# Spreading the remaining decay units and the ternary weight work over the key-only prologue steps of Scalar, Vector and Tensor

A Trainium2 kernel in raw Bass, reviewed for correctness before it was run.

## The reference

~~~python
import numpy as np
import jax
import jax.numpy as jnp
def _softmax(x, axis=-1):
    return jax.nn.softmax(x, axis=axis)
def _gelu(x):
    return jax.nn.gelu(x, approximate=True)
def _silu(x):
    return jax.nn.silu(x)
def _sigmoid(x):
    return jax.nn.sigmoid(x)
def _layernorm(x, axis=-1, eps=1e-05):
    m = jnp.mean(x, axis=axis, keepdims=True)
    v = jnp.var(x, axis=axis, keepdims=True)
    return (x - m) / jnp.sqrt(v + eps)
def _scatter_add(tgt, idx, src, axis=0):
    return tgt.at[idx].add(src)
def _segment_sum(src, seg, n):
    return jax.ops.segment_sum(src, seg, n)
kernel_name = 'mk_decoder_preln_d1_seqx_r8_18fdbc'
def setup_inputs(seed: int=0):
    np.random.seed(seed)
    _w = jnp.asarray
    def _rec_inputs():
        import jax
        import jax.numpy as jnp
        _rk = jax.random.key(seed)
        x = 7.22e-05 + 1 * jax.random.normal(jax.random.fold_in(_rk, 1), (64, 64, 256), jnp.float32)
        _lenS = 64 - jax.random.randint(jax.random.fold_in(_rk, 7), (64,), 0, max(1, 64 // 4) + 1, jnp.int32)
        _lenS2 = 64 - jax.random.randint(jax.random.fold_in(_rk, 8), (64,), 0, max(1, 64 // 4) + 1, jnp.int32)
        _ctx_512P = jax.random.normal(jax.random.fold_in(_rk, 11), (64, 16, 64), jnp.float32)
        _ctx_512c = jax.random.dirichlet(jax.random.fold_in(_rk, 511), 0.3 * jnp.ones((16,), jnp.float32), (64, 64))
        _ctx_512t = jnp.einsum('bsk,bkd->bsd', _ctx_512c, _ctx_512P)
        _ctx_512t = _ctx_512t * jax.lax.rsqrt(jnp.mean(jnp.square(_ctx_512t)) + 1e-12) * 0.953939
        ctx_512 = -0.000514642 + 1.00011 * (_ctx_512t + 0.3 * jax.random.normal(jax.random.fold_in(_rk, 611), (64, 64, 64), jnp.float32))
        return (x, ctx_512)
    x, ctx_512 = _rec_inputs()
    def _L0_attn_setup():
        import jax, jax.numpy as jnp
        import numpy as np
        H = 256
        HK = 16
        HV = 32
        DK = 128
        DV = 128
        KC = 4
        VE = HV // HK * DV
        B, T = (1, 64)
        def _causal_conv_silu(x, w, b):
            t = x.shape[1]
            kk = w.shape[1]
            xp = jnp.pad(x, ((0, 0), (kk - 1, 0), (0, 0)))
            y = b
            for j in range(kk):
                y = y + w[:, j] * xp[:, j:j + t, :]
            return jax.nn.silu(y)
        def _l2norm(x):
            return x / jnp.maximum(jnp.linalg.norm(x, axis=-1, keepdims=True), 1e-12)
        def _reference_tuple_inner(x, Wq, Wk, Wv, Wo, Wa, Wb, qcw, qcb, kcw, kcb, vcw, vcb):
            b, t, _ = x.shape
            q = _causal_conv_silu(x @ Wq, qcw, qcb).reshape(b, t, HK, DK)
            k = _causal_conv_silu(x @ Wk, kcw, kcb).reshape(b, t, HK, DK)
            v = _causal_conv_silu(x @ Wv, vcw, vcb).reshape(b, t, HK, VE)
            q = _l2norm(q)
            k = _l2norm(k)
            alpha = jax.nn.sigmoid(x @ Wa)
            beta = jax.nn.sigmoid(x @ Wb)
            state0 = jnp.zeros((b, HK, DK, VE), x.dtype)
            def step(state, inp):
                qt, kt, vt, at, bt = inp
                state = state * at[:, :, None, None]
                err = vt - jnp.einsum('bhkv,bhk->bhv', state, kt)
                state = state + bt[:, :, None, None] * jnp.einsum('bhk,bhv->bhkv', kt, err)
                ot = jnp.einsum('bhkv,bhk->bhv', state, qt)
                return (state, ot)
            xs = (q.transpose(1, 0, 2, 3), k.transpose(1, 0, 2, 3), v.transpose(1, 0, 2, 3), alpha.transpose(1, 0, 2), beta.transpose(1, 0, 2))
            state, outs = jax.lax.scan(step, state0, xs)
            out = outs.transpose(1, 0, 2, 3).reshape(b, t, HV * DV) @ Wo
            return (out, state)
        key = jax.random.key(seed)
        ks = jax.random.split(key, 13)
        s = 0.02
        def p(k, shape):
            return jax.random.normal(k, shape, jnp.float32) * s
        return {'x': jax.random.normal(ks[0], (B, T, H), jnp.float32), 'Wq': p(ks[1], (H, HK * DK)), 'Wk': p(ks[2], (H, HK * DK)), 'Wv': p(ks[3], (H, HV * DV)), 'Wo': p(ks[4], (HV * DV, H)), 'Wa': p(ks[5], (H, HK)), 'Wb': p(ks[6], (H, HK)), 'qcw': p(ks[7], (HK * DK, KC)), 'qcb': p(ks[8], (HK * DK,)), 'kcw': p(ks[9], (HK * DK, KC)), 'kcb': p(ks[10], (HK * DK,)), 'vcw': p(ks[11], (HV * DV, KC)), 'vcb': p(ks[12], (HV * DV,))}
    _L0_attn_all = _L0_attn_setup()
    _L0_attn_in = {k: v for k, v in _L0_attn_all.items() if k in ('Wq', 'Wk', 'Wv', 'Wo', 'Wa', 'Wb', 'qcw', 'qcb', 'kcw', 'kcb', 'vcw', 'vcb')}
    del _L0_attn_all
    def _L0_xattn_setup():
        import jax, jax.numpy as jnp
        import numpy as np
        B, S, E = (2, 256, 256)
        QH, KVH = (32, 8)
        D = E // QH
        G = QH // KVH
        DROPOUT = 1.0
        key = jax.random.key(seed)
        k1, k2, k3 = jax.random.split(key, 3)
        q = jax.random.normal(k1, (B, S, E), dtype=jnp.float32)
        k = jax.random.normal(k2, (B, S, E // G), dtype=jnp.float32)
        v = jax.random.normal(k3, (B, S, E // G), dtype=jnp.float32)
        return {'q': q, 'k': k, 'v': v}
    _L0_xattn_all = _L0_xattn_setup()
    _L0_xattn_in = {k: v for k, v in _L0_xattn_all.items() if k in ()}
    del _L0_xattn_all
    def _L0_ffn_setup():
        import jax, jax.numpy as jnp
        import numpy as np
        EPS = 1e-08
        def _bit_quant(w):
            scale = jnp.maximum(jnp.mean(jnp.abs(w)), EPS)
            w_ternary = jnp.clip(jnp.round(w / scale), -1.0, 1.0)
            return w + jax.lax.stop_gradient(w_ternary - w)
        key = jax.random.key(seed)
        k = jax.random.split(key, 5)
        emb, dff = (256, 1024)
        B, S = (4, 256)
        x = jax.random.normal(k[0], (B, S, emb), dtype=jnp.float32)
        w1 = jax.random.normal(k[1], (dff, emb), dtype=jnp.float32) * 0.02
        b1 = jax.random.normal(k[2], (dff,), dtype=jnp.float32) * 0.02
        w2 = jax.random.normal(k[3], (emb, dff), dtype=jnp.float32) * 0.02
        b2 = jax.random.normal(k[4], (emb,), dtype=jnp.float32) * 0.02
        return {'x': x, 'w1': w1, 'b1': b1, 'w2': w2, 'b2': b2}
    _L0_ffn_all = _L0_ffn_setup()
    _L0_ffn_in = {k: v for k, v in _L0_ffn_all.items() if k in ('w1', 'b1', 'w2', 'b2')}
    del _L0_ffn_all
    return {'x': x, 'ctx_512': ctx_512, 'L0_attn_Wq': _L0_attn_in['Wq'], 'L0_attn_Wk': _L0_attn_in['Wk'], 'L0_attn_Wv': _L0_attn_in['Wv'], 'L0_attn_Wo': _L0_attn_in['Wo'], 'L0_attn_Wa': _L0_attn_in['Wa'], 'L0_attn_Wb': _L0_attn_in['Wb'], 'L0_attn_qcw': _L0_attn_in['qcw'], 'L0_attn_qcb': _L0_attn_in['qcb'], 'L0_attn_kcw': _L0_attn_in['kcw'], 'L0_attn_kcb': _L0_attn_in['kcb'], 'L0_attn_vcw': _L0_attn_in['vcw'], 'L0_attn_vcb': _L0_attn_in['vcb'], 'L0_ffn_w1': _L0_ffn_in['w1'], 'L0_ffn_b1': _L0_ffn_in['b1'], 'L0_ffn_w2': _L0_ffn_in['w2'], 'L0_ffn_b2': _L0_ffn_in['b2']}
def reference(x, ctx_512, L0_attn_Wq, L0_attn_Wk, L0_attn_Wv, L0_attn_Wo, L0_attn_Wa, L0_attn_Wb, L0_attn_qcw, L0_attn_qcb, L0_attn_kcw, L0_attn_kcb, L0_attn_vcw, L0_attn_vcb, L0_ffn_w1, L0_ffn_b1, L0_ffn_w2, L0_ffn_b2):
    import jax
    import jax.numpy as jnp
    def _L0_attn_ref(x, Wq, Wk, Wv, Wo, Wa, Wb, qcw, qcb, kcw, kcb, vcw, vcb):
        import jax, jax.numpy as jnp
        import numpy as np
        H = 256
        HK = 16
        HV = 32
        DK = 128
        DV = 128
        KC = 4
        VE = HV // HK * DV
        B, T = (1, 64)
        def _causal_conv_silu(x, w, b):
            t = x.shape[1]
            kk = w.shape[1]
            xp = jnp.pad(x, ((0, 0), (kk - 1, 0), (0, 0)))
            y = b
            for j in range(kk):
                y = y + w[:, j] * xp[:, j:j + t, :]
            return jax.nn.silu(y)
        def _l2norm(x):
            return x / jnp.maximum(jnp.linalg.norm(x, axis=-1, keepdims=True), 1e-12)
        def _reference_tuple_inner(x, Wq, Wk, Wv, Wo, Wa, Wb, qcw, qcb, kcw, kcb, vcw, vcb):
            b, t, _ = x.shape
            q = _causal_conv_silu(x @ Wq, qcw, qcb).reshape(b, t, HK, DK)
            k = _causal_conv_silu(x @ Wk, kcw, kcb).reshape(b, t, HK, DK)
            v = _causal_conv_silu(x @ Wv, vcw, vcb).reshape(b, t, HK, VE)
            q = _l2norm(q)
            k = _l2norm(k)
            alpha = jax.nn.sigmoid(x @ Wa)
            beta = jax.nn.sigmoid(x @ Wb)
            state0 = jnp.zeros((b, HK, DK, VE), x.dtype)
            def step(state, inp):
                qt, kt, vt, at, bt = inp
                state = state * at[:, :, None, None]
                err = vt - jnp.einsum('bhkv,bhk->bhv', state, kt)
                state = state + bt[:, :, None, None] * jnp.einsum('bhk,bhv->bhkv', kt, err)
                ot = jnp.einsum('bhkv,bhk->bhv', state, qt)
                return (state, ot)
            xs = (q.transpose(1, 0, 2, 3), k.transpose(1, 0, 2, 3), v.transpose(1, 0, 2, 3), alpha.transpose(1, 0, 2), beta.transpose(1, 0, 2))
            state, outs = jax.lax.scan(step, state0, xs)
            out = outs.transpose(1, 0, 2, 3).reshape(b, t, HV * DV) @ Wo
            return (out, state)
        return _reference_tuple_inner(x, Wq, Wk, Wv, Wo, Wa, Wb, qcw, qcb, kcw, kcb, vcw, vcb)[0]
    def _L0_xattn_ref(q, k, v):
        import jax, jax.numpy as jnp
        import numpy as np
        B, S, E = (2, 256, 256)
        QH, KVH = (32, 8)
        D = E // QH
        G = QH // KVH
        DROPOUT = 1.0
        b, s, _ = q.shape
        qh = q.reshape(b, s, KVH, G, D).transpose(0, 2, 3, 1, 4)
        kh = k.reshape(b, s, KVH, D).transpose(0, 2, 1, 3)
        vh = v.reshape(b, s, KVH, D).transpose(0, 2, 1, 3)
        scale = 1.0 / jnp.sqrt(jnp.float32(D))
        scores = jnp.einsum('bkgsd,bktd->bkgst', qh, kh) * scale
        attn = jax.nn.softmax(scores, axis=-1) / DROPOUT
        out = jnp.einsum('bkgst,bktd->bkgsd', attn, vh)
        return out.transpose(0, 3, 1, 2, 4).reshape(b, s, E)
    def _L0_ffn_ref(x, w1, b1, w2, b2):
        import jax, jax.numpy as jnp
        import numpy as np
        EPS = 1e-08
        def _bit_quant(w):
            scale = jnp.maximum(jnp.mean(jnp.abs(w)), EPS)
            w_ternary = jnp.clip(jnp.round(w / scale), -1.0, 1.0)
            return w + jax.lax.stop_gradient(w_ternary - w)
        w1q = _bit_quant(w1)
        w2q = _bit_quant(w2)
        h = jnp.einsum('bsd,fd->bsf', x, w1q) + b1
        h = jax.nn.gelu(h, approximate=False)
        return jnp.einsum('bsf,df->bsd', h, w2q) + b2
    x = x + _L0_attn_ref(_layernorm(x, axis=-1), L0_attn_Wq, L0_attn_Wk, L0_attn_Wv, L0_attn_Wo, L0_attn_Wa, L0_attn_Wb, L0_attn_qcw, L0_attn_qcb, L0_attn_kcw, L0_attn_kcb, L0_attn_vcw, L0_attn_vcb)
    x = x + _L0_xattn_ref(_layernorm(x, axis=-1), ctx_512, ctx_512)
    x = x + _L0_ffn_ref(_layernorm(x, axis=-1), L0_ffn_w1, L0_ffn_b1, L0_ffn_w2, L0_ffn_b2)
    return x
_drawn_inputs = setup_inputs
def setup_inputs(seed=0):
    import zlib
    import numpy as np
    out = dict(_drawn_inputs(seed))
    spreads = {}
    factors = {'L0_attn_Wq': 8.0,
     'L0_attn_Wk': 8.0,
     'L0_attn_Wv': 8.0,
     'L0_attn_Wo': 8.0,
     'L0_attn_Wa': 8.0,
     'L0_attn_Wb': 8.0,
     'L0_attn_qcw': 8.0,
     'L0_attn_qcb': 8.0,
     'L0_attn_kcw': 8.0,
     'L0_attn_kcb': 8.0,
     'L0_attn_vcw': 8.0,
     'L0_attn_vcb': 8.0,
     'L0_ffn_b1': 38.045,
     'L0_ffn_b2': 64.0}
    for name, (base, spread) in spreads.items():
        noise = np.random.default_rng([zlib.crc32(name.encode()), seed]).standard_normal(out[name].shape)
        drawn = base * np.exp(spread * noise) if base else spread * noise
        out[name] = jnp.asarray(drawn.astype(out[name].dtype))
    for name, factor in factors.items():
        out[name] = (out[name] * factor).astype(out[name].dtype)
    return out
~~~

## The kernel before

This version deadlocked:

~~~text
DeadlockException: Deadlock detected!
simulate(): machine quiescent with 6 timeline(s) still parked — deadlock:
  core 0 I-11734: parked on SemWait { wait: SyncWait { sync_type: semaphore, id: 192, ant_name: Some("pg_done"), wait_mode: sem_ge_imm, wait_value: Some(4), wait_reg: None }, receive_overhead_ns: 12 }
  core 0 I-170: parked on SemWait { wait: SyncWait { sync_type: semaphore, id: 164, ant_name: Some("dec_exp"), wait_mode: sem_ge_imm, wait_value: Some(6), wait_reg: None }, receive_overhead_ns: 0 }
  core 0 I-2262: parked on SemWait { wait: SyncWait { sync_type: semaphore, id: 214, ant_name: Some("qs_mm"), wait_mode: sem_ge_imm, wait_value: Some(4), wait_reg: None }, receive_overhead_ns: 35 }
  core 0 I-2264: parked on DeviceAcquire { device: Engine { engine: Pool, component: WAIT_STAGE }, role: OTHER, parts: DeviceParts { mask: 65535, mode: 0 } }
  core 0 I-4064: parked on SemWait { wait: SyncWait { sync_type: semaphore, id: 189, ant_name: Some("conv3"), wait_mode: sem_ge_imm, wait_value: Some(13), wait_reg: None }, receive_overhead_ns: 4 }
  core 0 I-7669: parked on SemWait { wait: SyncWait { sync_type: semaphore, id: 123, ant_name: Some("ld_eq0"), wait_mode: sem_ge_imm, wait_value: Some(33), wait_reg: None }, receive_overhead_ns: 11 }
  The program has branches, so an instruction said to be still to come may never run.
[cut]
~~~

Parts that the change does not touch are left out, as marked.

~~~python
from contextlib import ExitStack
import numpy as np
import concourse.bass as bass
from concourse import mybir
ALU = mybir.AluOpType
ACT = mybir.ActivationFunctionType
F32 = mybir.dt.float32
F16 = mybir.dt.float16
AX_X = mybir.AxisListType.X
ds = bass.ds
P = 128
T = 64
E = 256
NB = 64
GT = 512
G = NB * T // GT
NP = GT // P
NH = 16
DK = 128
CD = 64
F = 1024
FB = F // P
WS = 64.0
D8 = 8
BL = 32
AHEAD = 4
NHEADS = G * NH
LOOPS = G - 2
JCUT = [0, 0, 7, 14, 21, 28, 31]
LANE_OPS = 8 + 2 * (BL - 1) + 3
WCOL = (256, 384, 0, 128)
COEF = (10, 15, 0, 5)
C_ID, C_LE, C_UTC, C_MQ = 0, 128, 256, 320
C_REP = 384
C_GM = C_REP + 256
NCST = C_GM + 4
# ... lines 37 to 50 left out
def build(nc, x, ctxT, ctxR, wall, wo, wab, cw, w1, b1, w2, b2, cst, out):
    ctx = ExitStack()
    with ctx:
        def sb(name, shape, dt=F32):
            return ctx.enter_context(nc.sbuf_tensor(name, shape, dt))
        def sem(name):
            return ctx.enter_context(nc.semaphore(name))
        WH = sb("WH", [P, 2, NH * 512], F16)
        WL = sb("WL", [P, 2, NH * 512], F16)
        WOS = sb("WOS", [P, 2, 2 * NH, E], F16)
        SCR = sb("SCR", [P, 8192])
        CST = sb("CST", [P, NCST])
        CW = sb("CW", [P, NH, 20])
        AB32 = sb("AB32", [P, 2, 32])
        ABH = sb("ABH", [P, 2, 32], F16)
        ABL = sb("ABL", [P, 2, 32], F16)
# ... lines 67 to 70 left out
        XP = sb("XP", [P, 2, NP, E])
        XN = sb("XN", [P, 2, NP, E])
        XB = sb("XB", [P, 2, 4, GT], F16)
        IDH = sb("IDH", [P, P], F16)
        MASKN = sb("MASKN", [P, 8, T], F16)
        XV = sb("XV", [P, 4, GT], F16)
        XK = sb("XK", [P, 4, GT], F16)
        STT6 = sb("STT6", [P, 2, NP, 6])
        MV = sb("MV", [P, 2, NP, 2])
        RSTD = sb("RSTD", [P, 2, NP])
        VE = sb("VE", [P, 2, NP])
        MHALF = sb("MHALF", [P, BL])
        PHALF = sb("PHALF", [P, BL])
        MONE = sb("MONE", [P, BL])
        Y = sb("Y", [P, 4, GT])
        KQ = sb("KQ", [P, 2, 2, GT])
        SQ = sb("SQ", [P, GT])
        NEG = sb("NEG", [P, NP, BL])
        U0S = sb("U0S", [P, NP, T])
        M = sb("M", [P, 2, NP, T])
        KN = sb("KN", [P, 2, BL])
        BLN = sb("BLN", [P, BL])
        QL = sb("QL", [P, BL])
        KD = sb("KD", [P, BL])
        RI = sb("RI", [P, BL])
        KNL = sb("KNL", [P, BL])
        QNL = sb("QNL", [P, BL])
        ONES = sb("ONES", [P, BL])
        VB = sb("VB", [P, 64, 2, 9])
        MX = sb("MX", [P, 2, 8])
        SMALL = sb("SMALL", [P, 8])
        def dram(name, shape, dt=F32):
            return nc.dram_tensor(name, shape, dt).ap()
        NBAT = G * 2
        XHD = dram("XHD", [G, P, 4, GT], F16)
        EQD = dram("EQD", [G, P, NH, 256])
        BED = dram("BED", [P, G * 64])
        PGD = dram("PGD", [NBAT, P, 8, 512])
        QSD = dram("QSD", [NBAT, 8, NP, P])
        ED = dram("ED", [NBAT, P, BL * BL])
        KND = dram("KND", [NBAT, P, BL])
        QND = dram("QND", [NBAT, P, BL])
# ... lines 113 to 115 left out
        V = XN[:, 0].rearrange("p a e -> p (a e)").rearrange("p (b t) -> p b t", t=GT)
        VHL = XN[:, 0].rearrange("p a e -> p (a e)").bitcast(F16).rearrange("p (k b t) -> p k b t", k=2, t=GT)
        VW = XN[:, 1]
        ZG = XV[:, :, :].rearrange("p c t -> p (c t)").bitcast(F32).rearrange("p (n h) -> p n h", h=32)
        XKF = XK[:, :, :].rearrange("p c t -> p (c t)").bitcast(F32)
        LA = M[:, :, :, :].rearrange("p k a t -> p (k a t)").rearrange("p (n h) -> p n h", h=NH)
        BEA = XKF[:, 512:1024].rearrange("p (g h a) -> p g h a", g=G, a=NP)
        XVF = XV[:, :, :].rearrange("p c t -> p (c t)").bitcast(F32)
        WRAW = [KQ[:, :, :, :].rearrange("p s k t -> p (s k t)"), XP[:, :, :, :].rearrange("p s a e -> p (s a e)")]
        EQB = [XN[:, i].rearrange("p a e -> p (a e)").rearrange("p (h t) -> p h t", t=T) for i in range(2)]
        RHQ = [XB[:, i].rearrange("p c t -> p (c t)").bitcast(F32).rearrange("p (h t) -> p h t", t=T) for i in range(2)]
        TERN = Y[:, 0:2, :].rearrange("p b t -> p (b t)")
        GEX = Y[:, 0:2, :].rearrange("p k (n h) -> p k n h", h=NH)
        LTA = Y[:, 2, :].rearrange("p (n h) -> p n h", h=NH)
        LTM = Y[:, 3, :].rearrange("p (n h) -> p n h", h=NH)
        LP = scr(0, 1024).rearrange("p (j i) -> p j i", j=BL)
        LPD = scr(0, 1024 + BL + 1)[:, 0:BL * (BL + 1)].rearrange("p (j i) -> p j i", j=BL)[:, :, 0]
        LY = scr(1024, 1024).rearrange("p (j i) -> p j i", j=BL)
        LYD = scr(1024, 1024 + BL + 1)[:, 0:BL * (BL + 1)].rearrange("p (j i) -> p j i", j=BL)[:, :, 0]
        LT_ = scr(2048, 1024)
        PGK = [scr(3072 + 512 * i, 512) for i in range(2)]
        PGV = [scr(4096 + 512 * i, 512).rearrange("p (a k t) -> p a k t", a=NP, k=2) for i in range(2)]
        PGVF = [scr(4096 + 512 * i, 512) for i in range(2)]
        EN = [scr(5120 + 512 * i, 512).rearrange("p (l t) -> p l t", t=T) for i in range(2)]
        T1 = [scr(6144 + 512 * i, 512).rearrange("p (l t) -> p l t", t=T) for i in range(2)]
        EQM = [scr(7168 + 256 * i, 256) for i in range(2)]
        QS = [scr(7680 + 128 * i, 128) for i in range(2)]
        WHF, WLF = [w[:, :, :].rearrange("p c n -> p (c n)").bitcast(F32) for w in (WH, WL)]
        WOF = WOS[:, :, :, :].rearrange("p k n e -> p (k n e)").bitcast(F32)
        KG = [f.rearrange("p (c b g t) -> p c b g t", c=2, b=8, g=4) for f in (scr(0, 4096), WLF[:, 0:4096])]
        ES = [WLF[:, 4096 + 512 * n:4608 + 512 * n] for n in range(8)]
        PT = [WHF[:, 512 * n:512 * n + 512].rearrange("p (q s) -> p q s", q=4) for n in range(8)]
        HH = WHF[:, 4096:6144].bitcast(F16).rearrange("p (f t) -> p f t", f=FB)
        HL = WHF[:, 6144:8192].bitcast(F16).rearrange("p (f t) -> p f t", f=FB)
        H = WOF[:, 0:4096].rearrange("p (f t) -> p f t", f=FB)
        XC = [WOF[:, 4096 + 1024 * n:5120 + 1024 * n].rearrange("p (a e) -> p a e", e=E) for n in range(3)]
        VBS = [VB, scr(4096, 1152).rearrange("p (n g d) -> p n g d", g=2, d=9)]
        VTS = [XVF[:, 512 * n:512 * n + 512].rearrange("p (b c) -> p b c", c=CD) for n in range(2)]
        QT = [KQ[:, n] for n in range(2)]
        RS = U0S[:, 0, 0:32]
        OB = M[:, 0].rearrange("p a t -> p (a t)").rearrange("p (n d) -> p n d", d=D8)
        ident = CST[:, C_ID:C_ID + 128]
        BANK = [ctx.enter_context(nc.psum_tensor(f"PS{i}", [P, GT], F32)) for i in range(8)]
        PJ = BANK[0:4]
        CH, VWB = BANK[4], BANK[5]
        AC = BANK[6:8]
# ... lines 162 to 165 left out
        SCB, TRB, PVB = BANK[0:2], BANK[2:4], BANK[4:6]
# ... lines 167 to 178 left out
        S = {n: sem(n) for n in names}
        LW = [S[f"ld_w{n}"] for n in range(4)]
# ... lines 181 to 202 left out
        def exists(h):
            return h is not None and (not isinstance(h[0], int) or 0 <= h[0] * NH + h[1] < NHEADS)
        def after(h, n):
            return not isinstance(h[0], int) or h[0] * NH + h[1] >= n
        DECB = [BANK[0:2], BANK[5:7]]
        UNITS = G * NP
        FIRST = NP
        AT_STEP = [1] * 8 + [2] * 10 + [0, 0]
        def units_of(v, k):
            if v is not None:
                return range(0)
            n0 = FIRST + sum(AT_STEP[:k[1]])
            return range(n0, n0 + AT_STEP[k[1]])
        def begins(v):
            return v is not None and isinstance(v[0], int) and v[0] * NH + v[1] == 0
        def schedule(eng, step):
            for k in range(NH + AHEAD):
# ... lines 220 to 230 left out
        def _(sp):
# ... lines 232 to 370 left out
            def keep(g):
                sp.wait_ge(S["xa_done"], at(g * 2 + 2))
                sp.nop(nofuse=True)
                sp.dma_start(X1D[ds(g, 1)].rearrange("o p n e -> (o p) n e"), XP[:, 0]).then_inc(S["st_x1"], 16)
            def stored_eq(units):
                for s in range(2):
                    sp.wait_ge(S[f"st_eq{s}"], at(8 * units))
            sp.wait_ge(S["zero_e"], at(2))
            stored_eq(NP)
# ... lines 380 to 383 left out
            def step(v, k):
                ph = k[1] % 8
                if ph == 1 and exists(back(k, 17)):
                    sp.wait_ge(S["st_le"], batches(back(k, 17), 48, 48))
                    sp.nop(nofuse=True)
                if v is None and k[1] == NH - 1:
                    stored_eq(2 * NP)
                if v is None and k[1] == 11:
                    sp.wait_ge(S["tern_done"], 7)
                    sp.dma_start(WRAW[1], w2).then_inc(S["ld_tern2"], 16)
                if v is None and k[1] == NH + AHEAD - 1:
                    stored_eq(UNITS)
                    load_values((0, 0))
# ... lines 397 to 406 left out
                if begins(v):
                    sp.wait_ge(S["tern_done"], 11)
                for n in units_of(v, k):
                    store_eq(n)
                if exists(back(k, 1)):
# ... lines 412 to 594 left out
        def _(act):
            start_counts(act, "act")
            A_ = nc.scalar
# ... lines 598 to 618 left out
            A_.activation(LTA, GEX[:, 0], ACT.Ln).then_inc(S["gate_s"], 1)
            def exponents(n):
                s = n % 2
                act.wait_ge(S["dec_mm"], at(n + 1))
# ... lines 623 to 627 left out
            for n in range(FIRST):
                exponents(n)
            def tap(h, b):
                act.wait_ge(S[f"proj{b}"], heads(h, 1, 1))
# ... lines 632 to 636 left out
                A_.activation(Y[:, b, :], PJ[b][:, :], ACT.Identity, scale=CW[:, h[1] % NH, cw0 + 3:cw0 + 4],
                              bias=CW[:, h[1] % NH, cw0 + 4:cw0 + 5]).then_inc(S[f"tap{b}"], 1)
            def silu_v(v, b):
                act.wait_ge(S[f"conv{b}"], heads(v, 3, 3))
                act.wait_ge(S["vw_mm"], heads(v, 2))
                A_.activation(VHL[:, 0, b, :], Y[:, b, :], ACT.Silu)
                A_.activation(Y[:, b, :], Y[:, b, :], ACT.Silu).then_inc(S[f"silu{b}"], 1)
            def silu_kq(k, b):
                act.wait_ge(S[f"conv{b}"], heads(k, 3, 3))
                if after(k, 2):
                    act.wait_ge(S["gr_mm"], heads(back(k)))
                    act.wait_ge(S["sq"], heads(back(k)))
                A_.activation(KQ[:, k[1] % 2, 3 - b, :], Y[:, b, :], ACT.Silu).then_inc(S[f"silu{b}"], 1)
            def values(w, half):
                g, off = w
                kn = (off // 8) % 2
                act.wait_ge(S["vw_mm"], heads(w, 2, half + 1))
                act.wait_ge(S["out_mm"], heads(w))
                act.wait_ge(S[f"ld_kn{kn}"], groups(w, 64, 64))
                for i in range(2):
                    a = 2 * half + i
                    l = 4 * (off % 8) + a
                    ins = A_.activation(VW[:, a, :], VWB[:, E * i:E * i + E], ACT.Copy, scale=KN[:, kn, l:l + 1])
                ins.then_inc(S["vw_ev"], 1)
            def inverse_parts(v):
                act.wait_ge(S["nu_mm"], heads(v, 1, 1))
                act.wait_ge(S["h_mm"], heads(v))
                A_.activation(NEG[:, :, :], psN, ACT.Copy, scale=-1.0)
                A_.activation(U0S[:, :, :], psU, ACT.Copy).then_inc(S["n_ev"], 1)
            def query_sums(k):
                s = k[1] % 2
                act.wait_ge(S["qs_mm"], heads(k, 1, 1))
                act.wait_ge(S[f"st_qs{s}"], pairs(k, 16))
                A_.activation(QS[s], psQ, ACT.Copy).then_inc(S["qs_ev"], 1)
            def step(v, k):
                w, kp, kq = (None if v is None else back(v)), back(k), back(k, 2)
                if begins(v):
                    for s in range(2):
                        act.wait_ge(S[f"st_eq{s}"], at(8 * UNITS))
                if exists(kp):
                    silu_kq(kp, 2)
                if exists(v):
                    tap(v, 0)
                if exists(w):
                    values(w, 0)
                if exists(kp):
                    silu_kq(kp, 3)
                if exists(v):
                    inverse_parts(v)
                if exists(kq):
                    query_sums(kq)
                if exists(v):
                    tap(v, 1)
                    silu_v(v, 0)
                if exists(w):
                    values(w, 1)
                if exists(k):
                    tap(k, 2)
                if exists(v):
                    silu_v(v, 1)
                if exists(k):
                    tap(k, 3)
            schedule(act, step)
            def queries(i):
                for c in range(2):
                    act.wait_ge(S["tr_a"], at(2 * i + c + 1))
                    if i >= 2:
                        act.wait_ge(S["sc_mm"], at(8 * i - 8))
                    A_.activation(QT[i % 2][:, c, :], TRB[c][:, :], ACT.Copy).then_inc(S["qt_done"], 1)
            def ffn_rows(i):
                for c in range(2):
                    act.wait_ge(S["tr_b"], at(2 * i + c + 1))
                    act.wait_ge(S["f1_mm"], at(FB * i))
                    A_.activation(XB[:, 0, c, :], TRB[c][:, :], ACT.Copy).then_inc(S["xh2"], 1)
            def exponentials(i, u):
                for j in range(2):
                    n = 16 * i + 2 * u + j
                    act.wait_ge(S["sub_done"], at(n + 1))
                    A_.activation(ES[n % 8], ES[n % 8], ACT.Exp, scale=float(D8) ** -0.5).then_inc(S["exp_done"], 1)
            def transposed(i, u):
                for j in range(2):
                    n = 16 * i + 2 * u + j
                    act.wait_ge(S["pt_mm"], at(n + 1))
                    act.wait_ge(S["pv_mm"], at(4 * i + u // 2 - 1))
                    A_.activation(PT[n % 8], TRB[j][:, :].rearrange("p (q s) -> p q s", q=4), ACT.Copy).then_inc(S["pt_done"], 1)
            def gelus(i):
                for f in range(FB):
                    act.wait_ge(S["f1_mm"], at(FB * i + f + 1))
                    act.wait_ge(S["hl_done"], at(FB * (i - 1) + f + 1 if i else 0))
                    A_.activation(H[:, f, :], TRB[f % 2][:, :], ACT.Gelu, bias=B1[:, f:f + 1]).then_inc(S["gelu_done"], 1)
            queries(0)
            for i in range(G):
                for u in range(8):
                    if u == 3 and i:
                        gelus(i - 1)
                    if u == 7 and i + 1 < G:
                        queries(i + 1)
                    exponentials(i, u)
                    transposed(i, u)
                    if u == 1 and i:
                        ffn_rows(i - 1)
            ffn_rows(G - 1)
            gelus(G - 1)
        @block.vector
        def _(dve):
            start_counts(dve, "dve")
            V_ = nc.vector
            dve.wait_ge(S["ld_const"], 80)
            V_.tensor_copy(ABH[:, :, :], AB32[:, :, :]).then_inc(S["conv_scaled"], 1)
            cwv = CW[:, :, :].rearrange("p h (b n) -> p (h b) n", n=5)[:, :, 0:4]
            V_.tensor_scalar(cwv, cwv, 1.0 / WS, None, ALU.mult).then_inc(S["conv_scaled"], 1)
            dve.wait_ge(S["conv_scaled"], 2)
            V_.tensor_tensor(ABL[:, :, :], AB32[:, :, :], ABH[:, :, :], ALU.subtract).then_inc(S["conv_scaled"], 1)
            V_.tensor_copy(IDH[:, :], ident).then_inc(S["conv_scaled"], 1)
            V_.tensor_scalar(MASKN[:, :, :], CST[:, C_MQ:C_MQ + 64][:, None, :].broadcast_to([P, 8, T]), 500.0, -500.0,
                             ALU.mult, ALU.add).then_inc(S["conv_scaled"], 1)
            def pair_stats(done, n0, src):
                dve.wait_ge(S[done], at(n0))
                for p in range(NP):
                    V_.bn_stats(STT6[:, 0, p, :], src[:, p, :]).then_inc(S[done], 1)
            def norm_stats(done, n0):
                dve.wait_ge(S[done], at(n0 + 4))
                dve.nop(nofuse=True)
# ... lines 760 to 811 left out
            for s in range(2):
                dve.wait_ge(S[f"st_xh{s}"], at(64))
            def decay_rows(n):
                if n >= 2:
                    dve.wait_ge(S["dec_mm"], at(n - 1))
                V_.tensor_tensor(RHQ[n % 2], CST[:, C_MQ:C_MQ + 64][:, None, :].broadcast_to([P, NH, T]),
                                 LA[:, n, :][:, :, None].broadcast_to([P, NH, T]), ALU.mult).then_inc(S["rhq_done"], 1)
            for n in range(FIRST + AT_STEP[0]):
                decay_rows(n)
            for u in range(2):
                V_.memset(EN[u], 0.0).then_inc(S["zero_e"], 1)
# ... lines 823 to 838 left out
                dve.wait_ge(S["tern_done"], m)
                V_.tensor_scalar(TERN, WRAW[1][:, cols], SMALL[:, 6 + n:7 + n], None, ALU.is_lt).then_inc(S["tern_done"], 1)
                dve.wait_ge(S["tern_done"], m + 1)
                V_.scalar_tensor_tensor(dst[:, cols], WRAW[1][:, cols], SMALL[:, n:n + 1], TERN, ALU.is_gt, ALU.subtract).then_inc(S["tern_done"], 1)
            def conv(h, b, m):
                if m == 1:
                    dve.wait_ge(S[f"tap{b}"], heads(h, 1, 1))
                else:
                    dve.wait_ge(S[f"conv{b}"], heads(h, 3, m - 1))
                yv = Y[:, b, :].rearrange("p (n t) -> p n t", t=T)
                pv = PJ[b][:, :].rearrange("p (n t) -> p n t", t=T)
                cw0 = COEF[b]
                V_.scalar_tensor_tensor(yv[:, :, m:T], pv[:, :, 0:T - m], CW[:, h[1] % NH, cw0 + 3 - m:cw0 + 4 - m], yv[:, :, m:T],
                                        ALU.mult, ALU.add).then_inc(S[f"conv{b}"], 1)
            def state_product(v):
                u = (v[1] // 2) % 2
                l0 = 4 * (v[1] % 2)
                dve.wait_ge(S["h_mm"], heads(v, 1, 1))
                dve.wait_ge(S[f"ld_t{u}"], quads(v, 32, 32))
                dve.wait_ge(S["out_mm"], heads(back(v)) if after(v, 2) else at(0))
                V_.scalar_tensor_tensor(M[:, v[1] % 2], psU, 1.0 / WS, T1[u][:, l0:l0 + 4, :], ALU.mult, ALU.mult).then_inc(S["m_done"], 1)
            def low_values(v, b):
                dve.wait_ge(S[f"silu{b}"], heads(v, 1, 1))
                dve.wait_ge(S["vw_mm"], heads(v, 2))
                V_.tensor_tensor(VHL[:, 1, b, :], Y[:, b, :], VHL[:, 0, b, :], ALU.subtract).then_inc(S["vl_done"], 1)
            def decayed_grams(k):
                s = k[1] % 2
                dve.wait_ge(S["gr_mm"], heads(k, 1, 1))
                dve.wait_ge(S[f"ld_eq{s}"], pairs(k, 16, 16))
                dve.wait_ge(S[f"st_pg{s}"], pairs(k, 16))
                V_.tensor_tensor(PGK[s].rearrange("p (a k t) -> p a k t", a=NP, k=2), gram,
                                 EQM[s].rearrange("p (a t) -> p a t", a=NP)[:, :, None, :].broadcast_to([P, NP, 2, T]), ALU.mult).then_inc(S["pg_done"], 1)
            def residual(g):
                dve.wait_ge(S["out_mm"], at(g * NH + NH))
                dve.wait_ge(S["ld_xa"], at(g * 16 + 16))
                for n in range(2):
                    xv = XP[:, 0, 2 * n:2 * n + 2, :].rearrange("p a e -> p (a e)")
                    V_.tensor_tensor(xv, AC[n][:, :], xv, ALU.add).then_inc(S["xa_done"], 1)
            def step(v, k):
                if exists(v):
                    if v[1] % NH == 1 and after(v, NH):
                        residual(v[0] + (v[1] // NH - 1))
                if exists(back(k)):
                    for m in (1, 2, 3):
                        conv(back(k), 3, m)
                if exists(v):
                    for m in (1, 2, 3):
                        conv(v, 0, m)
                    conv(v, 1, 1)
                    conv(v, 1, 2)
                    state_product(v)
                    conv(v, 1, 3)
                    low_values(v, 0)
                if exists(k):
                    for m in (1, 2, 3):
                        conv(k, 2, m)
                if exists(v):
                    low_values(v, 1)
                if exists(back(k)):
                    decayed_grams(back(k))
            schedule(dve, step)
            residual(G - 1)
            def sums(i, side, ln, pairs):
                if pairs[0] == 0:
                    dve.wait_ge(S[ln], at(13 * i))
                for p in pairs:
                    V_.bn_stats(STT6[:, side, p, :], XC[i % 3][:, p, :]).then_inc(S[ln], 1)
            def moments(i, side, ln):
                dve.wait_ge(S[ln], at(13 * i + 4))
                for p in range(NP):
                    V_.bn_aggr(MV[:, side, p, :], STT6[:, side, p, :]).then_inc(S[ln], 1)
                dve.wait_ge(S[ln], at(13 * i + 8))
                V_.tensor_scalar(VE[:, side], MV[:, side, :, 1], 1e-5, None, ALU.add).then_inc(S[ln], 1)
            def normalized(i, side, ln, rstd, tr):
                dve.wait_ge(S[rstd], at(i + 1))
                dve.wait_ge(S[tr], at(2 * i))
                for p in range(NP):
                    V_.tensor_scalar(XN[:, side, p, :], XC[i % 3][:, p, :], MV[:, side, p, 0:1], RSTD[:, side, p:p + 1],
                                     ALU.subtract, ALU.mult).then_inc(S[ln], 1)
            def shifted_scores(i, u):
                for j in range(2):
                    n = 16 * i + 2 * u + j
                    dve.wait_ge(S["sc_mm"], at(8 * i + u + 1))
                    dve.wait_ge(S["sub_done"], at(n - 1) if n >= 2 else at(0))
                    V_.tensor_reduce(MX[:, j, :], SCB[j][:, :].rearrange("p (n t) -> p n t", t=T), AX_X, ALU.max).then_inc(S["mx_done"], 1)
                    dve.wait_ge(S["mx_done"], at(n + 1))
                    if n >= 8:
                        dve.wait_ge(S["pt_mm"], at(n - 7))
                    V_.tensor_tensor(ES[n % 8].rearrange("p (n t) -> p n t", t=T), SCB[j][:, :].rearrange("p (n t) -> p n t", t=T),
                                     MX[:, j, :][:, :, None].broadcast_to([P, 8, T]), ALU.subtract).then_inc(S["sub_done"], 1)
            def attended(i, p):
                n = 4 * i + p
                pv = PVB[p % 2][:, 0:288].rearrange("p (n d) -> p n d", d=9)
                dve.wait_ge(S["pv_mm"], at(n + 1))
                dve.wait_ge(S["ob_done"], at(n))
                V_.reciprocal(RS[:, :], pv[:, :, 8]).then_inc(S["rs_done"], 1)
                dve.wait_ge(S["rs_done"], at(n + 1))
                dve.wait_ge(S["nrm_done"], at(n))
                V_.tensor_tensor(OB[:, :, :], pv[:, :, 0:8], RS[:, :][:, :, None].broadcast_to([P, 32, D8]), ALU.mult).then_inc(S["ob_done"], 1)
                dve.wait_ge(S["ob_done"], at(n + 1))
                V_.tensor_tensor(XC[i % 3][:, p, :], XC[i % 3][:, p, :], OB[:, :, :].rearrange("p n d -> p (n d)"), ALU.add).then_inc(S["nrm_done"], 1)
                dve.wait_ge(S["nrm_done"], at(n + 1))
                sums(i, 1, "ln_b", (p,))
            def low_rows(i):
                for c in range(2):
                    dve.wait_ge(S["xh2"], at(2 * i + c + 1))
                    dve.wait_ge(S["f1_mm"], at(FB * i))
                    V_.tensor_tensor(XB[:, 0, 2 + c, :], TRB[c][:, :], XB[:, 0, c, :], ALU.subtract).then_inc(S["xl2"], 1)
            def low_gelus(i, fs):
                for f in fs:
                    dve.wait_ge(S["hh_done"], at(FB * i + f + 1))
                    V_.tensor_tensor(HL[:, f, :], H[:, f, :], HH[:, f, :], ALU.subtract).then_inc(S["hl_done"], 1)
            def results(i):
                dve.wait_ge(S["f2_mm"], at(FB * i + FB))
                for n in range(2):
                    xv = XC[i % 3][:, 2 * n:2 * n + 2, :]
                    dve.wait_ge(S["b2_done"], at(2 * i + n + 1))
                    V_.tensor_tensor(xv, AC[n][:, :].rearrange("p (a e) -> p a e", a=2), xv, ALU.add).then_inc(S["x3_done"], 1)
            def arrived(i):
                dve.wait_ge(S[f"ld_y{i % 3}"], at(16 * (i // 3) + 16))
                sums(i, 0, "ln_a", range(NP))
# ... lines 960 to 989 left out
        def _(pe):
# ... lines 991 to 1020 left out
            gates(G - 1)
            def decays(n):
                pe.wait_ge(S["rhq_done"], at(n + 1))
                if n >= 2:
# ... lines 1025 to 1030 left out
            for n in range(FIRST):
                decays(n)
            pe.wait_ge(S["w_split"], 12)
            pe.wait_ge(S["zeroed"], 2)
# ... lines 1035 to 1057 left out
            def chain_free(v, k):
                if exists(back(k, 2)):
                    pe.wait_ge(S["pg_done"], heads(back(k, 1)))
                if v is not None:
                    pe.wait_ge(S["m_done"], heads(v))
            def off_diagonal(v):
# ... lines 1064 to 1087 left out
                pe.wait_ge(S["n_ev"], heads(v, 1, 1))
                if exists(back(k, 2)):
                    pe.wait_ge(S["qs_ev"], heads(back(k, 2), 1, 1))
                pe.nop(nofuse=True)
                for a in range(NP):
                    for n in range(2):
                        lo, hi = 64 * n, 64 * n + 32
                        ins = mm(psU[lo:lo + 32, a, :], NEG[hi:hi + 32, a, :], U0S[hi:hi + 32, a, :], start=False, stop=True,
                                 tile_position=(hi, lo), skip_group_check=True)
                ins.then_inc(S["h_mm"], 1)
            def outputs(w):
                g, off = w
                pe.wait_ge(S["vw_ev"], heads(w, 2, 2))
                pe.wait_ge(S["m_done"], heads(w, 1, 1))
                if off % NH == 0:
                    pe.wait_ge(S["xa_done"], groups(w, 2))
                pe.nop(nofuse=True)
                for a in range(NP):
                    for n in range(2):
                        b = slice(64 * n, 64 * n + 64)
                        ins = mm(AC[a // 2][b, E * (a % 2):E * (a % 2) + E], M[b, off % 2, a, :], VW[b, a, :],
                                 start=(off % NH == 0 and a % 2 == 0), stop=(off % NH == NH - 1), tile_position=(64 * n, 64 * n), skip_group_check=True)
                ins.then_inc(S["out_mm"], 1)
            def grams(v, k):
                kp = back(k)
                if exists(v):
                    pe.wait_ge(S["m_done"], heads(v, 1, 1))
                if exists(back(k, 2)):
                    pe.wait_ge(S["qs_ev"], heads(back(k, 2), 1, 1))
                for b in (2, 3):
                    pe.wait_ge(S[f"silu{b}"], heads(kp, 1, 1))
                s = kp[1] % 2
                for a in range(NP):
                    for n in range(2):
                        c0 = P * a + 64 * n
                        ins = mm(gram[64 * n:64 * n + 64, a], KQ[:, s, 0, c0:c0 + 64], KQ[:, s, :, c0:c0 + 64], start=True, stop=True)
                ins.then_inc(S["gr_mm"], 1)
            def step(v, k):
                if begins(v):
                    pe.wait_ge(S["dec_exp"], at(UNITS))
                units = units_of(v, k)
                w = None if v is None else back(v)
                if exists(v):
                    project(v, 0, XV, "ld_xv")
                if exists(w):
                    values(w, 0)
                chain_free(v, k)
                if exists(v):
                    off_diagonal(v)
                if exists(back(k, 2)):
                    query_sums(back(k, 2))
                if exists(v):
                    diagonal(v)
                    project(v, 1, XV, "ld_xv")
                if exists(w):
                    values(w, 1)
                if exists(v):
                    correction(v, k)
                if exists(k):
                    project(k, 2, XK, "ld_xk")
                if exists(w):
                    outputs(w)
                if exists(back(k)):
                    grams(v, k)
                if exists(k):
                    project(k, 3, XK, "ld_xk")
            schedule(pe, step)
            pe.wait_ge(S["conv0"], at(3 * NHEADS))
            pe.wait_ge(S["conv1"], at(3 * NHEADS))
            pe.wait_ge(S["conv2"], at(3 * NHEADS))
            pe.wait_ge(S["conv3"], at(3 * NHEADS))
            pe.wait_ge(S["m_done"], at(NHEADS))
            pe.wait_ge(S["xa_done"], at(2 * G))
            pe.wait_ge(S["tern_done"], 11)
            pe.wait_ge(S["vw_ev"], at(2 * NHEADS))
            def rows_transposed(i, side, ln, done):
                pe.wait_ge(S[ln], at(13 * i + 13))
                for c in range(2):
                    for p in range(NP):
                        ins = nc.tensor.transpose(TRB[c][:, P * p:P * p + P], XN[:, side, p, P * c:P * c + P], ident)
                    ins.then_inc(S[done], 1)
            def scores(i, u):
                p, h = u // 2, u % 2
                pe.wait_ge(S["sub_done"], at(16 * i + 2 * u))
                if u == 0:
                    pe.wait_ge(S["qt_done"], at(2 * i + 2))
                    pe.wait_ge(S[f"ld_kg{i % 2}"], at(512 * (i // 2) + 512))
                for c in range(2):
                    for n in range(2):
                        b = 2 * p + n
                        for j in range(2):
                            r = 2 * h + j
                            ins = mm(SCB[j][64 * n:64 * n + 64, 256 * c:256 * c + 256], QT[i % 2][32 * r:32 * r + 32, c, T * b:T * b + T],
                                     KG[i % 2][32 * r:32 * r + 32, c, b].rearrange("p g t -> p (g t)"), start=True, stop=True, tile_position=(32 * r, 64 * n))
                ins.then_inc(S["sc_mm"], 1)
            def transposes_of(i, u):
                if u == 2 and i:
                    pe.wait_ge(S["xl2"], at(2 * i))
                if u == 3 and i:
                    pe.wait_ge(S["gelu_done"], at(FB * i))
                if u == 7 and i + 1 < G:
                    pe.wait_ge(S["qt_done"], at(2 * i + 4))
                for j in range(2):
                    n = 16 * i + 2 * u + j
                    pe.wait_ge(S["exp_done"], at(n + 1))
                    if n >= 2:
                        pe.wait_ge(S["pt_done"], at(n - 1))
                    for q in range(4):
                        ins = nc.tensor.transpose(TRB[j][:, P * q:P * q + P], ES[n % 8][:, P * q:P * q + P], ident)
                    ins.then_inc(S["pt_mm"], 1)
            def weighted(i, p):
                n = 4 * i + p
                pe.wait_ge(S["pt_done"], at(4 * n + 4))
                if n >= 2:
                    pe.wait_ge(S["ob_done"], at(n - 1))
                if p == 0:
                    pe.wait_ge(S["vb_done"], at(2 * i + 2))
                for r in range(4):
                    for q in range(4):
                        kv = 4 * (q // 2) + r
                        for b2 in range(2):
                            col = (2 * kv + q % 2) * 18
                            ins = mm(PVB[p % 2][64 * b2:64 * b2 + 64, col:col + 18], PT[(4 * n + r) % 8][:, q, 64 * b2:64 * b2 + 64],
                                     VBS[i % 2][:, 8 * (2 * p + b2) + kv].rearrange("p g d -> p (g d)"), start=True, stop=True)
                ins.then_inc(S["pv_mm"], 1)
            def hidden(i, fs):
                for f in fs:
# ... lines 1215 to 1267 left out
_NAMES = ["x", "ctxT", "ctxR", "wall", "wo", "wab", "cw", "w1", "b1", "w2", "b2", "cst"]
def kernel(**inp):
# ... lines 1270 to 1295 left out
    for name in _NAMES:
        v = _np.ascontiguousarray(vals[name])
        arrays[f"in_{name}"] = v
        args.append(nc.dram_tensor(f"in_{name}", v.shape, _mybir.dt.from_np(v.dtype), kind="ExternalInput").ap())
    out = nc.dram_tensor("out", (G, P, NP, E), _mybir.dt.float32, kind="ExternalOutput").ap()
# ... lines 1301 to 1305 left out
~~~

## The change

The kernel builds 32 decay-factor units, and only the first four are made before the head schedule. The change issues the other 28 inside the twenty prologue steps in which keys run ahead of values: Vector prepares rows one step early, Tensor multiplies them between projections, and Scalar takes the exponentials for the sync queue to store. It also places the feed-forward weight scaling and ternarization in those steps. This supplies the counts that the sync queue and the later phases already wait for.

~~~diff
--- before.py
+++ after.py
@@ -693,10 +693,15 @@
                 if exists(k):
                     tap(k, 2)
                 if exists(v):
                     silu_v(v, 1)
+                units = units_of(v, k)
+                for n in units[:1]:
+                    exponents(n)
                 if exists(k):
                     tap(k, 3)
+                for n in units[1:]:
+                    exponents(n)
             schedule(act, step)
             def queries(i):
                 for c in range(2):
                     act.wait_ge(S["tr_a"], at(2 * i + c + 1))
@@ -895,8 +900,18 @@
                 if exists(v):
                     low_values(v, 1)
                 if exists(back(k)):
                     decayed_grams(back(k))
+                if v is None:
+                    if k[1] + 1 < len(AT_STEP):
+                        for n in units_of(v, (k[0], k[1] + 1)):
+                            decay_rows(n)
+                    if k[1] == 2:
+                        ternary_scales()
+                    if k[1] in (3, 5):
+                        ternary(0, k[1] // 4)
+                    if k[1] in (17, 19):
+                        ternary(1, k[1] // 18)
             schedule(dve, step)
             residual(G - 1)
             def sums(i, side, ln, pairs):
                 if pairs[0] == 0:
@@ -1144,14 +1159,18 @@
                 if exists(v):
                     correction(v, k)
                 if exists(k):
                     project(k, 2, XK, "ld_xk")
+                for n in units[:1]:
+                    decays(n)
                 if exists(w):
                     outputs(w)
                 if exists(back(k)):
                     grams(v, k)
                 if exists(k):
                     project(k, 3, XK, "ld_xk")
+                for n in units[1:]:
+                    decays(n)
             schedule(pe, step)
             pe.wait_ge(S["conv0"], at(3 * NHEADS))
             pe.wait_ge(S["conv1"], at(3 * NHEADS))
             pe.wait_ge(S["conv2"], at(3 * NHEADS))
~~~

## The check

The check is the build for the chip, then a run in the instruction-level simulator with its race detector on. The run must end, and the outputs must be finite and agree with the reference within bounds. The ways it can end:

A. it passes
B. a data race: two accesses to the same memory (SBUF, PSUM or DRAM) that nothing orders, a PSUM bank conflict among them
C. a semaphore race: a wait that different increments can meet, or an increment or clear that is not ordered with a wait and can change what the wait sees
D. deadlock or hang: instructions wait on each other for ever, whether the build finds the cycle, the simulator stops, or the run times out
E. NaN or inf turns up in an output or on the way
F. wrong values: finite, but they differ from the reference by more than the check allows
G. a read of memory that was never written or still holds another tile's data, or an access out of bounds
H. the build refuses the kernel: no space, an operand or instruction that the hardware rules do not allow, or a check of the builder such as low-precision accumulation
I. the chip stops the program with an error

## The review, before the run

**Old stop.** `FIRST` is 4, so `dec_exp` received only four unit increments. The other parked waits (`pg_done` 4, `qs_mm` 4, `conv3` 13, `ld_eq0` 33) are each one above a natural count, so `at` appears to carry a base of one. The parked `dec_exp` 6 is then `store_eq(4)` of step 0. The change supplies that unit.

**Unit counts.** `AT_STEP` sums to 8 + 20 = 28, and 4 + 28 = 32 = `UNITS`. Step 8 starts at unit 12; step 17 holds units 30 and 31; steps 18 and 19 hold none. Vector makes units 0 to 4 before the schedule, then the next step's units at each step's end, so none is skipped or repeated. With `v` present, `units_of` returns `range(0)`, so loop and tail are unchanged.

**Cycle check at two units per step.**
- At the end of step k-1, Vector's `decay_rows(n0+1)` needs `decays(n0-1)`, the last Tensor work of step k-1.
- That work needs rows from Vector's step k-2, and presumably exponentials from Scalar's step k-2. The projection before it needs `conv3` from the start of Vector's step k-1. No edge points forward.
- Scalar takes its first unit after `tap(k, 2)` and its second after `tap(k, 3)`, matching Tensor's order.

**Sync queue.** It now blocks in step k until Scalar's exponentials of step k. The eq load for head k+1 follows, and Vector needs it at step k+2. A PG store of head k-1 is likewise needed at step k+2. The XK load for group 1 must be issued before the `store_eq` calls of step 16; that code is not shown. If it came after them, `tap(16, 2)` and `store_eq` would wait on each other.

**RHQ in XB.** Vector writes slot n%2 only after `dec_mm` for unit n-2. Safe.

**LA in M.** The last read is at the end of Vector's step 16. `state_product` overwrites M later on the same engine. Safe, because `state_product` first waits for `h_mm`, which Tensor raises after its waits for `rhq_done`.

**DECB.** Banks 0, 1, 5 and 6 are free of value work in the prologue; keys use 2, 3 and 4. Tensor waits `S["dec_exp"], at(UNITS)` before the first value projection. The Trainium skill's PSUM page forbids two engines in one bank and quadrant at once; these bank sets are disjoint.

**EQB in XN.** Scalar waits for all stores, `at(8 * UNITS)`, before the value path writes XN. Each `st_eq` slot gets 16 DMAs, 256 increments, which matches. If `exponents` waits for the store of unit n-2, as a two-slot buffer requires, one DMA per semaphore is in flight and the wait at step 15 is unambiguous.

**EQD order.** Group 1 loads follow `stored_eq(2 * NP)` at step 15; later groups follow `stored_eq(UNITS)` at step 19. Safe.

**Ternary counts.** Each `ternary` call adds 2. Scales must add 3 to match waits of 7 and 11. The halves are 3//4 = 0, 5//4 = 1, 17//18 = 0, 19//18 = 1. The sync queue reloads `WRAW[1]` at step 11 after count 7, and waits for 11 when values begin. The wait on `ld_tern2` is in unseen lines. `WRAW[0]` lies in KQ, which Scalar overwrites from step 1, so `ternary_scales` at step 2 must use sums taken earlier.

**Same-engine hazards.** `ternary` waits on its own counter before rewriting or reading TERN, as the Trainium skill's VectorE page asks for a read after a write.

**Numerics.** The arithmetic per unit is that of the first four units.

**Least trusted place.** TERN is `Y[:, 0:2, :]`, and `ternary(1, 1)` runs at the end of Vector's step 19. XV is loaded before the schedule, so `proj0` for the first value head does not depend on it. Scalar's `tap(v, 0)` then writes `Y[:, 0, :]`. The visible `begins(v)` waits on Scalar and Tensor cover `st_eq` and `dec_exp`, not `tern_done`. Five lines of `tap` are hidden; besides `cw0` and a `vl_done` wait they have room for a `tern_done` wait. Without one there or in `project`, this is a data race. The explicit 11s elsewhere suggest the author tracked it.

Chances: A 62, B 13, C 3, D 12, E 1, F 5, G 2, H 1, I 1.

Forecast: A

## The result

The version failed with a data race.

~~~text
RaceCondition: Single-core race (core 0)
WRITE(Y) without proper synchronization with prior op READ(Y) which is DVE instruction #333, but this WRITE is only synchronized with DVE instructions through #330.
Prior Instruction I-8116 : DVE TensorScalarPtr wait:S[tern_done]>=10 out=[dt.float16@W2_set+1024:[[2048, 128], [1, 1024]]] in=[dt.float32@XP_set+1024:[[2048, 128], [1, 1024]], dt.float32@SMALL_set+1:[[8, 128], [1, 1]], dt.float32@Y_set:[[2048, 128], [1, 1024]]] op0=AluOpType.is_gt reverse0=False op1=AluOpType.subtract reverse1=False apply_transpose=False is_tensor_scalar_addr=False is_scalar_tensor_tensor=True is_tensor_tensor_scan=False negate_second_output=False  update:S[tern_done]++1
Current Instruction I-4450 : ACT Activation wait:S[vl_done]>=1 out=[dt.float32@Y_set:[[2048, 128], [1, 512]]] in=[dt.float32@PS0_set:[[512, 128], [1, 512]], dt.float32@CW_set+14:[[320, 128], [1, 1]], dt.float32@CW_set+13:[[320, 128], [1, 1]], 0] func=ActivationFunctionType.Identity  update:S[tap0]++1
~~~

## The repair

A later version passed the same check. Against the failing version:

~~~diff
--- before.py
+++ after.py
@@ -382,19 +382,19 @@
             load_eq((0, 0))
             load_eq((0, 1))
             def step(v, k):
                 ph = k[1] % 8
                 if ph == 1 and exists(back(k, 17)):
                     sp.wait_ge(S["st_le"], batches(back(k, 17), 48, 48))
                     sp.nop(nofuse=True)
                 if v is None and k[1] == NH - 1:
                     stored_eq(2 * NP)
-                if v is None and k[1] == 11:
+                if v is None and k[1] == 9:
                     sp.wait_ge(S["tern_done"], 7)
                     sp.dma_start(WRAW[1], w2).then_inc(S["ld_tern2"], 16)
                 if v is None and k[1] == NH + AHEAD - 1:
                     stored_eq(UNITS)
                     load_values((0, 0))
                 if exists(v):
                     v1 = (v[0], v[1] + 1)
                     if exists(v1):
                         load_values(v1)
@@ -667,18 +667,19 @@
                 s = k[1] % 2
                 act.wait_ge(S["qs_mm"], heads(k, 1, 1))
                 act.wait_ge(S[f"st_qs{s}"], pairs(k, 16))
                 A_.activation(QS[s], psQ, ACT.Copy).then_inc(S["qs_ev"], 1)
             def step(v, k):
                 w, kp, kq = (None if v is None else back(v)), back(k), back(k, 2)
                 if begins(v):
                     for s in range(2):
                         act.wait_ge(S[f"st_eq{s}"], at(8 * UNITS))
+                    act.wait_ge(S["tern_done"], 11)
                 if exists(kp):
                     silu_kq(kp, 2)
                 if exists(v):
                     tap(v, 0)
                 if exists(w):
                     values(w, 0)
                 if exists(kp):
                     silu_kq(kp, 3)
                 if exists(v):
@@ -903,20 +904,20 @@
                     decayed_grams(back(k))
                 if v is None:
                     if k[1] + 1 < len(AT_STEP):
                         for n in units_of(v, (k[0], k[1] + 1)):
                             decay_rows(n)
                     if k[1] == 2:
                         ternary_scales()
                     if k[1] in (3, 5):
                         ternary(0, k[1] // 4)
-                    if k[1] in (17, 19):
-                        ternary(1, k[1] // 18)
+                    if k[1] in (15, 17):
+                        ternary(1, k[1] // 16)
             schedule(dve, step)
             residual(G - 1)
             def sums(i, side, ln, pairs):
                 if pairs[0] == 0:
                     dve.wait_ge(S[ln], at(13 * i))
                 for p in pairs:
                     V_.bn_stats(STT6[:, side, p, :], XC[i % 3][:, p, :]).then_inc(S[ln], 1)
             def moments(i, side, ln):
                 dve.wait_ge(S[ln], at(13 * i + 4))
~~~

## Which parts matter

Each of these was run through the same check:

- only the part of the repair at lines 391 to 391 (from `if v is None and k[1] == 11:`) of the failing version: failed with a data race, as before
- only the part of the repair at lines 676 to 676 (from `if exists(kp):`) of the failing version: passed the check
- only the part of the repair at lines 912 to 913 (from `if k[1] in (17, 19):`) of the failing version: passed the check

## Why

**The fault.** `TERN = Y[:, 0:2, :].rearrange("p b t -> p (b t)")` is scratch inside Y, and Scalar's `tap(v, 0)` writes `Y[:, 0, :]`. The change runs `ternary(1, 1)` at the end of Vector's step 19, the last step without values. Nothing makes Scalar wait for it before that write.

**The prior instruction.** The waits on 7 and 11 imply that the scales bring `tern_done` to 3, and each `ternary` call adds 2. The calls then end at 5, 7, 9 and 11. A wait of 10 is therefore the second instruction of the fourth call, `ternary(1, 1)`. The operands agree: `SMALL_set+1` and the second half of `XP_set` and `W2_set`. It reads all 1024 columns of TERN, which are Y blocks 0 and 1.

**The current instruction.** It writes Y from offset 0, takes PS0 as input and updates `tap0`, so it is `tap(v, 0)`. The race falls on the first value head, in the step after step 19. The wait shown, `S[vl_done]>=1`, gives no order against the ternary work, because `low_values` has not run yet and 1 appears to be the base count.

**Why the report stops at #330.** Before `tap(v, 0)`, Scalar runs `silu_kq(kp, 2)`, which waits for the last `conv2` increment of key 19. Vector issues that in step 19 as `conv(k, 2, 3)`. After it come `decayed_grams` and the two `ternary` instructions: three operations, matching 331 to 333 if the numbers count these operations. `decay_rows` adds none there, since `k[1] + 1 < len(AT_STEP)` is 20 < 20.

The other routes do not help:
- Sync's visible wait for `S["tern_done"], 11` is at `begins(v)`, after it issued `load_values((0, 0))` at step 19.
- Tensor's visible wait at `begins(v)` is on `dec_exp`, and its wait for 11 comes after the schedule.
- `silu_kq(kp, 3)` waits for a `conv3` that Vector runs after the ternary work, but it follows `tap(v, 0)`. Of the two taps that write TERN's columns, it would protect only `tap(v, 1)`.

**The repair.** Two parts each remove the fault alone, as the runs show.
- `act.wait_ge(S["tern_done"], 11)` in Scalar's `begins(v)` block passed alone. The eleventh count is the increment of the reading instruction itself, so this is a direct order and a cure.
- Moving the second matrix to `if k[1] in (15, 17):` passed alone. 15//16 is 0 and 17//16 is 1, so the halves are unchanged. The last read then ends Vector's step 17, ahead of `conv(k, 2, 3)` of step 19, which Scalar already waits for. This is a real order too, but it holds by position: moving the work late again would reopen the race.

Sync's change from `k[1] == 11` to `k[1] == 9` failed alone with the same kind of race. It brings the load of `w2` forward, presumably to suit the earlier ternary steps. Since the move to 15 and 17 passed without it, this check does not need it.

**Not settled.** The hidden lines of `tap` and `project` are known only through the report, which shows that they gave no order past #330. Nothing shows whether the simulated timing would have produced wrong values.

## On a chip

Harm is possible: if Scalar overwrote `Y[:, 0, :]` before Vector had read it, the columns of W2 ternarized from that half of TERN would be wrong with no error, and every token group's feed-forward would use them. The Trainium skill's big-picture page says that the engines run independently and that unsynchronised access to one memory is a real hazard. Whether a chip's timing would lose this race is not run.

## The review in hindsight

The review named the cause exactly and chose another letter. Its least trusted place is this very pair, `ternary(1, 1)` against `tap(v, 0)` over Y, and it says that without a `tern_done` wait the result is a data race. It then gave B 13 against 62 for A.

The weak step is "The explicit 11s elsewhere suggest the author tracked it." Those waits sit on Sync and Tensor, and the review had itself shown that Sync's comes after the load of the first values. They appear to order other buffers, such as the reload of XP, and say nothing about Scalar's write to Y.

The hidden lines of `tap` could not be read, but the visible code leaned toward the race. `tap` runs for every head, while a `tern_done` wait is needed once. Scalar's `begins(v)` block is where one-time waits stand, and it held only `st_eq`.

The review also stopped before listing what Scalar did wait for. `silu_kq(kp, 2)` reaches Vector's `conv(k, 2, 3)` of step 19, three operations short of the last read. That narrow miss would have raised the chance of B.

## What to carry to other kernels

When work is moved into a prologue and uses a main-loop buffer as scratch, find the first main-loop write to that buffer on every engine and the last scratch access. Then name the wait that joins those two. A wait for the same count on another engine's queue does not order the writer unless a chain leads from that wait to it. Where order comes only from an earlier instruction on the same engine, count how many instructions lie after the one that is waited for.
